# A change to a kernel

A Trainium2 kernel in raw Bass. Each change is traced through the code before it is run; then its result is given, and at the end why.

## The inputs

From the reference program:

~~~python
kernel_name = 'mk_xattn_ffn_d1_seqx_r4_3cb367'
~~~

The reference program's inputs, by name, type and shape:

~~~text
x: float32 [4, 1024, 256]
ctx_768: float32 [4, 77, 192]
mask_BxS2_bf1: bool [4, 77]
L0_xattn_Wq: float32 [256, 256]
L0_xattn_Wk: float32 [192, 256]
L0_xattn_Wv: float32 [192, 256]
L0_xattn_Wo: float32 [256, 256]
L0_ffn_shared_up: float32 [1024, 256]
L0_ffn_shared_gate: float32 [1024, 256]
L0_ffn_shared_down: float32 [256, 1024]
L0_ffn_routed_up: float32 [7, 1024, 256]
L0_ffn_routed_gate: float32 [7, 1024, 256]
L0_ffn_routed_down: float32 [7, 256, 1024]
L0_ffn_router_w: float32 [7, 256]
~~~

## The kernel

This version passes the check below. Parts that the changes do not touch are left out, as marked.

~~~python
import concourse.bass as bass
from concourse import mybir
from contextlib import ExitStack
F32 = mybir.dt.float32
F32R = mybir.dt.float32r
I32 = mybir.dt.int32
U8 = mybir.dt.uint8
BF16 = mybir.dt.bfloat16
ACT = mybir.ActivationFunctionType
ALU = mybir.AluOpType
AX = mybir.AxisListType
P = 128
B, N, D = 4, 1024, 256
M, DC = 77, 192
H, HD = 16, 16
F, E = 1024, 7
TOK = B * N
TILES = TOK // P
TPB_LOG = 3
KT = D // P
HH = H // 2
SC = HH * M
CH = -(-SC // P)
SP_ = CH * P
VW = HD + 1
FIRST_HEAD = [c * P // M for c in range(CH)]
HEADS_IN = [min(HH - 1, (c * P + P - 1) // M) - c * P // M + 1 for c in range(CH)]
HMAX = max(HEADS_IN)
BLK = 256
NBLK = TOK // BLK
FT = F // P
WCOLS = 3 * KT * F
EPS_LN = 1e-5
EPS_TOP = 1e-9
UNROLL = 4
LX = 3
PIECE = WCOLS // TILES
WCH = 1024
NW = WCOLS // WCH
CONST_LOADS, CTX_LOADS = 9, 8
def cut(o, n):
    return slice(o, o + n)
def bc(ap, axis, n):
    a = ap.unsqueeze(axis)
    return a.to_broadcast([n if k == axis else s for k, s in enumerate(a.shape)])
def program(nc, x, ctx_t, mask, mask_t, wq, wk, wv, wo, router, experts, ident, head_sel, val_sel, upper,
            expert_no, token_no, pads, out):
    xn2_d = nc.dram_tensor("xn2_d", (TOK + P, D), F32, kind="Internal").ap()
    x1_d = nc.dram_tensor("x1_d", (TOK, D), F32, kind="Internal").ap()
    val_d = nc.dram_tensor("val_d", (B, H * M, VW), F32, kind="Internal").ap()
    table_d = nc.dram_tensor("table_d", (E * TOK, 2), I32, kind="Internal").ap()
    with ExitStack() as stack:
        def sb(name, shape, dt=F32):
            return stack.enter_context(nc.sbuf_tensor(name, shape, dt))
        def sem(name):
            return stack.enter_context(nc.semaphore(name))
        def sems(name, n):
            return [sem(f"{name}{k}") for k in range(n)]
# ... lines 59 to 65 left out
        taken = {"A": 0, "B": 0}
        def part(phase, *shape):
            n = 1
            for k in shape:
                n *= k
            o = taken[phase]
            taken[phase] = o + n
            assert taken[phase] <= 5 * FT * P
            ap = arena[:, cut(o, n)]
            if len(shape) == 2:
                ap = ap.rearrange("p (a b) -> p a b", a=shape[0])
            return ap
# ... lines 78 to 96 left out
        attT = sb("attT", [P, KT, P])
# ... lines 98 to 100 left out
        logits = sb("logits", [P, TILES, E])
# ... lines 102 to 104 left out
        ones_b = sb("ones_b", [P, P], BF16)
        masks_b = sb("masks_b", [P, TILES, E], BF16)
        before_b = sb("before_b", [P, TILES, E], BF16)
        total_b = sb("total_b", [P, E], BF16)
        expert_s = sb("expert_s", [P, 2, E])
        token_s = sb("token_s", [P, TILES + 1], I32)
        pay = sb("pay", [P, 2, TILES, 2], I32)
# ... lines 112 to 114 left out
        def route_part(k):
            return keys_f[:, cut(k * TILES * E, TILES * E)].rearrange("p (t e) -> p t e", e=E)
        def route_col(k):
            return keys_f[:, cut(6 * TILES * E + k * TILES, TILES)]
        r_prob, r_sel, r_one, r_two, r_sum, r_pos = (route_part(k) for k in range(6))
        r_a, r_p1, r_p2, r_b, r_w = (route_col(k) for k in range(5))
# ... lines 121 to 129 left out
        ps = stack.enter_context(nc.psum_tensor("ps", [P, 8, 512], F32))
        S0, T0, T1, M1, M2 = 0, 4, 5, 6, 7
        XT_BANK, GATE, UP, Y_BANK, RANK = 0, 1, 3, 5, 7
# ... lines 133 to 153 left out
        pe_xt, pe_qp, pe_ot, pe_wo, pe_x2t, pe_r = (sem(n) for n in ("pe_xt", "pe_qp", "pe_ot", "pe_wo", "pe_x2t", "pe_r"))
        pe_s, pe_eta, pe_etb, pe_pv = (sems(n, 2) for n in ("pe_s", "pe_eta", "pe_etb", "pe_pv"))
        ac_xnt, ac_qt, ac_ont, ac_x2t = (sem(n) for n in ("ac_xnt", "ac_qt", "ac_ont", "ac_x2t"))
# ... lines 157 to 159 left out
        dv_shifted, ac_route, dv_masks, pe_rank, dv_pos, dv_counts, st_table = (sem(n) for n in ("dv_shifted", "ac_route", "dv_masks", "pe_rank", "dv_pos", "dv_counts", "st_table"))
        b_xin, b_x1, b_out, b_gather, b_slots_g, b_slots_s, b_add = (sem(n) for n in ("b_xin", "b_x1", "b_out", "b_gather", "b_slots_g", "b_slots_s", "b_add"))
        b_t, b_xhi, b_xlo, b_y, b_ysb = (sem(n) for n in ("b_t", "b_xhi", "b_xlo", "b_y", "b_ysb"))
        b_g, b_u, b_silu, b_h, b_hhi, b_hlo = (sems(n, 4) for n in ("b_g", "b_u", "b_silu", "b_h", "b_hhi", "b_hlo"))
        ld_raw, b_whi, b_wlo = sem("ld_raw"), sem("b_whi"), sem("b_wlo")
        waited = {name: sem(f"{name}_waited") for name in ("DVE", "Pool", "SP")}
        block = stack.enter_context(nc.Block())
        def phase_a(eng, step, first, last, with_batch=False):
            batch = lambda f: [f] if with_batch else []
            lo, hi = UNROLL, TILES - UNROLL
            for i in range(first, lo):
                step(i % UNROLL, lambda o, i=i: 0 <= i + o < TILES, lambda o, i=i: i + o, *batch(lambda o, i=i: (i + o) >> TPB_LOG))
            with eng.Fori(lo // UNROLL, hi // UNROLL) as u:
                t = u * UNROLL
                at = {o: eng.snap(t + o, min_val=lo + o, max_val=hi - UNROLL + o)
                      for o in range(-LX - 1, 2 * UNROLL)}
                if with_batch:
                    of_body = eng.snap(u >> 1, min_val=0, max_val=B - 1)
                    before = eng.snap((t - 1) >> TPB_LOG, min_val=0, max_val=B - 1)
                    batches = {-1: before, **{o: of_body for o in range(UNROLL)}}
                for j in range(UNROLL):
                    step(j, lambda o: True, lambda o, j=j: at[j + o], *batch(lambda o, j=j: batches[j + o]))
            for i in range(hi, last + 1):
                step(i % UNROLL, lambda o, i=i: 0 <= i + o < TILES, lambda o, i=i: i + o, *batch(lambda o, i=i: (i + o) >> TPB_LOG))
        def uses(tile, slot, ring):
            return ((tile - slot) >> (ring.bit_length() - 1)) + 1
        def routed(eng, begin, new_expert, finish):
            g = eng.alloc_register(f"{eng.engine.name}_g")
            def next_block(e, b, was, now):
                n = eng.snap(g, min_val=NBLK + 1, max_val=(E + 1) * NBLK - 1)
                begin(e, b, n, was, now)
                eng.reg_add(g, g, 1)
            def blocks(e, par):
                n = eng.value_load(counts[0:1, 0, bass.ds(e, 1)], min_val=1, max_val=NBLK)
                with eng.Fori(0, 5) as q:
                    with eng.If(q * 3 + 1 < n):
                        with eng.Fori(0, 3) as j:
                            b = eng.snap(q * 3 + j + 1, min_val=1, max_val=NBLK - 1)
                            with eng.If(b < n):
                                next_block(e, b, par, par)
                            eng.nop()
                    eng.nop()
            eng.wait_ge(dv_counts, 1)
            begin(0, 0, NBLK, 0, 1)
            eng.reg_mov(g, NBLK + 1)
            if new_expert:
                new_expert(0, 1, None)
            blocks(0, 1)
            with eng.Fori(0, (E - 1) // 2) as v:
                v = eng.snap(v, min_val=0, max_val=(E - 1) // 2 - 1)
                for k in range(2):
                    e = eng.snap(v * 2 + (1 + k), min_val=1 + k, max_val=E - 2 + k)
                    next_block(e, 0, 1 - k, k)
                    if new_expert:
                        new_expert(e, k, v)
                    blocks(e, k)
            finish(eng.snap(g, min_val=NBLK + E, max_val=(E + 1) * NBLK))
        def apart(eng):
            eng.sem_inc(waited[eng.engine.name], 1)
        def rows(ap, r, n=2):
            return ap[bass.ds(r, n * P), :].rearrange("(t p) d -> p t d", p=P)
        @block.sync
        def _(sp):
# ... lines 223 to 266 left out
            sp.wait_ge(po_wlo, TILES)
            sp.dma_start(raw[:], experts[1]).then_inc(ld_raw, 16)
            sp.wait_ge(b_t, 1)
            sp.dma_start(xin[:], rows(xn2_d, BLK)).then_inc(b_xin, 16)
# ... lines 271 to 278 left out
            sp.dma_start(rows(out, (NBLK - 2) * BLK), y[:]).then_inc(b_out, 16)
            sp.dma_start(x1b[:], rows(x1_d, (NBLK - 1) * BLK)).then_inc(b_x1, 16)
            last_row = sp.alloc_register("sp_last_row")
            def begin(e, b, g, was, now):
                if isinstance(g, int):
                    sp.wait_ge(st_table, 16 * 2 * TILES)
                    sp.dma_start(slots_g[:], rows(table_d, 0)).then_inc(b_slots_g, 16)
                    sp.wait_ge(b_ysb, NBLK)
                    sp.dma_start(rows(out, (NBLK - 1) * BLK), y[:]).then_inc(b_out, 16)
                    sp.reg_mov(last_row, 0)
                    return
                row = sp.snap(e * TOK + b * BLK, min_val=BLK, max_val=E * TOK - BLK)
                sp.wait_ge(b_gather, (g - NBLK) * 32)
                sp.dma_start(slots_g[:], rows(table_d, row)).then_inc(b_slots_g, 16)
                end(g)
                sp.reg_mov(last_row, row)
            def end(g):
                before = sp.snap(last_row, min_val=0, max_val=E * TOK - BLK)
                sp.wait_ge(b_add, (g - NBLK) * 32)
                sp.dma_start(slots_s[:], rows(table_d, before)).then_inc(b_slots_s, 16)
            def finish(g):
                end(g)
                sp.wait_ge(b_out, 16 * NBLK)
                sp.wait_ge(b_add, (g - NBLK) * 32 + 32)
                apart(sp)
            routed(sp, begin, None, finish)
        @block.gpsimd
        def _(po):
            def deviation(mv, s_eps, s_pow, s_dev, n):
                po.tensor_scalar(mv[:, 1:2], mv[:, 1:2], EPS_LN, None, ALU.add).then_inc(s_eps, 1)
                po.wait_ge(s_eps, n)
                po.tensor_tensor(mv[:, 1:2], mv[:, 1:2], power[:], ALU.pow).then_inc(s_pow, 1)
                po.wait_ge(s_pow, n)
                apart(po)
                po.tensor_scalar(mv[:, 2:3], mv[:, 0:1], mv[:, 1:2], -1.0, ALU.mult, ALU.mult).then_inc(s_dev, 1)
# ... lines 314 to 316 left out
            def step(s, has, tile):
# ... lines 318 to 325 left out
                if has(-2):
# ... lines 327 to 331 left out
                    po.tensor_tensor(w_lo[0][:, bass.ds(o, PIECE)], raw[:, bass.ds(o, PIECE)],
                                     w_hi[0][:, bass.ds(o, PIECE)].bitcast(F32), ALU.subtract).then_inc(po_wlo, 1)
            phase_a(po, step, -2, TILES + 1)
            po.wait_ge(dv_pos, 1)
            po.wait_ge(ld_pads, 16)
            for t in range(TILES):
                for k in range(2):
                    po.indirect_dma_start(out=table_d, out_offset=bass.IndirectOffsetOnAxis(ap=pos[:, k, t:t + 1], axis=0),
                                          in_=pay[:, k, t, :], in_offset=None).then_inc(st_table, 16)
            def begin(e, b, g, was, now):
                r = g - NBLK
                po.wait_ge(b_slots_g, r * 16 + 16)
                po.wait_ge(b_t, g)
                apart(po)
                for t in range(2):
                    po.indirect_dma_start(out=xin[:, t, :], out_offset=None, in_=xn2_d,
                                          in_offset=bass.IndirectOffsetOnAxis(ap=slots_g[:, t, 0:1], axis=0)).then_inc(b_gather, 16)
                if not isinstance(g, int):
                    add(g)
            def add(g):
                r = g - NBLK
                po.wait_ge(b_ysb, g)
                for t in range(2):
                    po.wait_ge(b_add, r * 32 + 16 * t)
                    apart(po)
                    po.indirect_dma_start(out=out, out_offset=bass.IndirectOffsetOnAxis(ap=slots_s[:, t, 0:1], axis=0),
                                          in_=y[:, t, :], in_offset=None, compute_op=ALU.add).then_inc(b_add, 16)
            def first_expert(e, par, v):
                if v is None:
                    po.wait_ge(b_out, 16 * NBLK)
                    po.wait_ge(st_zero, 32)
                    for t in range(2):
                        if t:
                            po.wait_ge(b_add, 16)
                        po.indirect_dma_start(out=out, out_offset=bass.IndirectOffsetOnAxis(ap=token_s[:, TILES:TILES + 1], axis=0),
                                              in_=zero[:], in_offset=None, compute_op=ALU.add).then_inc(b_add, 16)
            routed(po, begin, first_expert, add)
        @block.tensor
        def _(pe):
# ... lines 371 to 384 left out
            def transpose_probs(half):
                for c in range(CH):
                    bank, col = (T0, c * P) if c < 3 else (T1, (c - 3) * P)
                    i = nc.tensor.transpose(ps[:, bank, cut(col, P)], prob[:, half, cut(c * P, P)], ident_s[:])
                    if c == 2:
                        i.then_inc(pe_eta[half], 1)
                i.then_inc(pe_etb[half], 1)
            def attend(half, batch):
                for c in range(CH):
                    n = HEADS_IN[c] * VW
                    i = mm(ps[:, M2, cut((half * HH + FIRST_HEAD[c]) * VW, n)], probT[:, half, cut(c * P, P)],
                           vals[:, batch, half, cut(c * HMAX * VW, n)] if isinstance(batch, int) else
                           vals[:, bass.ds(batch, 1), half, cut(c * HMAX * VW, n)],
                           start=half == 0 and c == 0, stop=half == 1 and c == CH - 1, skip_group_check=True)
                i.then_inc(pe_pv[half], 1)
            def score(half, batch):
                for q in range(2):
                    n = SC // 2
                    i = mm(ps[:, S0 + 2 * half + q, 0:n], qT[:, half, :],
                           keys[:, batch, half, cut(q * n, n)] if isinstance(batch, int) else
                           keys[:, bass.ds(batch, 1), half, cut(q * n, n)], start=True, stop=True)
                i.then_inc(pe_s[half], 1)
            def transpose_rows(dst, src):
                for k in range(KT):
                    i = nc.tensor.transpose(dst[:, cut(k * P, P)], src[:, cut(k * P, P)], ident_s[:])
                return i
# ... lines 411 to 479 left out
            def transpose_block(g, wait):
                wait()
                if not (isinstance(g, int) and g == 0):
                    pe.wait_ge(b_xlo, g)
                for k in range(KT):
                    for t in range(2):
                        i = nc.tensor.transpose(ps[:, XT_BANK, cut(k * BLK + t * P, P)], xin[:, t, cut(k * P, P)], ident_s[:])
                i.then_inc(b_t, 1)
            def down(g, par):
                if not (isinstance(g, int) and g == 1):
                    pe.wait_ge(b_ysb, g - 1)
                for p in range(4):
                    pe.wait_ge(b_hhi[p], g)
                    pe.wait_ge(b_hlo[p], g)
                    for t in range(2):
                        for f in (2 * p, 2 * p + 1):
                            o = 2 * KT * F + f * D
                            for n, (a, w) in enumerate(((hid_hi, w_hi), (hid_lo, w_hi), (hid_hi, w_lo))):
                                i = mm(ps[:, Y_BANK + t, 0:D], a[:, f, cut(t * P, P)], w[par][:, cut(o, D)],
                                       start=f == 0 and n == 0, stop=f == FT - 1 and n == 2)
                i.then_inc(b_y, 1)
            def gate_up(g, par):
                pe.wait_ge(b_xlo, g + 1)
                for p in range(4):
                    if p >= 2:
                        pe.wait_ge(b_h[p - 2], g + 1)
                    for m, (bank, ready) in enumerate(((GATE + p % 2, b_g[p]), (UP + p % 2, b_u[p]))):
                        for f in range(2):
                            for k in range(KT):
                                o = (m * KT + k) * F + (2 * p + f) * P
                                for n, (w, a) in enumerate(((w_hi, xT_hi), (w_hi, xT_lo), (w_lo, xT_hi))):
                                    i = mm(ps[:, bank, cut(f * BLK, BLK)], w[par][:, cut(o, P)], a[:, k, :],
                                           start=k == 0 and n == 0, stop=k == KT - 1 and n == 2)
                        i.then_inc(ready, 1)
            def shared(g):
                transpose_block(g, lambda: pe.wait_ge(b_xin, g * 16 + 16))
                if not (isinstance(g, int) and g == 0):
                    down(g, 0)
                gate_up(g, 0)
            pe.wait_ge(po_wlo, TILES)
            shared(0)
            shared(1)
            pe.wait_ge(dv_masks, 1)
            mm(ps[:, RANK, 0:TILES * E], upper_s[:], masks_b[:].rearrange("p t e -> p (t e)"), start=True, stop=False)
            mm(ps[:, RANK, 0:TILES * E], ones_b[:], before_b[:].rearrange("p t e -> p (t e)"), start=False, stop=True)
            mm(ps[:, RANK, cut(TILES * E, E)], ones_b[:], total_b[:], start=True, stop=True).then_inc(pe_rank, 1)
            with pe.Fori(2, NBLK) as g:
                shared(pe.snap(g, min_val=2, max_val=NBLK - 1))
            def begin(e, b, g, was, now):
                transpose_block(g, lambda: pe.wait_ge(b_gather, (g - NBLK) * 32 + 32))
                down(g, was)
                if isinstance(b, int):
                    pe.wait_ge(b_wlo, (e + 1) * NW)
                gate_up(g, now)
            routed(pe, begin, None, lambda g: down(g, 1))
        @block.scalar
        def _(ac):
            for dst, src in ((ctx_s[:, 0, :], ctx_t[0:P, :]), (ctx_s[0:DC - P, 1, :], ctx_t[P:DC, :]),
# ... lines 538 to 540 left out
                             (mask_k[0:M, :], mask_t)):
                ac.dma_start(dst, src).then_inc(ld_ctx, 16)
            def copy(dst, src):
                return nc.scalar.activation(dst, src, ACT.Copy)
            def soften(half, n):
                ac.wait_ge(dv_sub[half], n)
                nc.scalar.activation(prob[:, half, 0:SC], prob[:, half, 0:SC], ACT.Exp, scale=HD ** -0.5).then_inc(ac_exp[half], 1)
            def probs_a(half, n):
                ac.wait_ge(pe_eta[half], n)
                copy(probT[:, half, 0:3 * P], ps[:, T0, 0:3 * P]).then_inc(ac_eta[half], 1)
            def normalise(dst, src, mv):
                return nc.scalar.activation(dst, src, ACT.Identity, bias=mv[:, 2:3], scale=mv[:, 1:2])
            def step(s, has, tile):
                if has(-1):
                    probs_a(1, tile(-1) + 1)
                if has(-LX):
                    ac.wait_ge(pe_x2t, tile(-LX) + 1)
                    copy(xn2T[:].rearrange("p k n -> p (k n)"), ps[:, M1, 0:D]).then_inc(ac_x2t, 1)
                if has(1):
                    ac.wait_ge(pe_xt, tile(1) + 1)
                    copy(xnT[:].rearrange("p k n -> p (k n)"), ps[:, M1, 0:D]).then_inc(ac_xnt, 1)
                if has(0):
                    soften(0, tile(0) + 1)
                if has(1):
                    ac.wait_ge(pe_qp, tile(1) + 1)
                    copy(qT[:].rearrange("p k n -> p (k n)"), ps[:, M1, D:2 * D]).then_inc(ac_qt, 1)
                if has(-2):
                    ac.wait_ge(po_dev2, tile(-2) + 1)
                    if has(-4):
                        ac.wait_ge(pe_x2t, tile(-4) + 1)
                        ac.wait_ge(st_xn2[s % 2], uses(tile(-4), s % 2, 2) * 16)
                    normalise(xn2[:, s % 2, :], x1[:, s % 2, :], mv2[:, s % 2, :]).then_inc(ac_xn2, 1)
                if has(-1):
                    ac.wait_ge(pe_ot, tile(-1) + 1)
                    copy(attT[:].rearrange("p k n -> p (k n)"), ps[:, T1, D:2 * D]).then_inc(ac_ont, 1)
                if has(0):
                    soften(1, tile(0) + 1)
                    probs_a(0, tile(0) + 1)
                if has(2):
                    ac.wait_ge(po_dev1, tile(2) + 1)
                    if has(0):
                        ac.wait_ge(pe_xt, tile(0) + 1)
                    normalise(xn[:, s % 2, :], xa[:, (s + 2) % UNROLL, :], mv1[:, s % 2, :]).then_inc(ac_xn, 1)
            phase_a(ac, step, -2, TILES + LX - 1)
            def act_block(g):
                ac.wait_ge(b_t, g + 1)
                copy(xT_hi[:].rearrange("p k n -> p (k n)"), ps[:, XT_BANK, :]).then_inc(b_xhi, 1)
                def high(p):
                    ac.wait_ge(b_h[p], g + 1)
                    copy(hid_hi[:, cut(2 * p, 2), :], hid[:, cut(2 * p, 2), :]).then_inc(b_hhi[p], 1)
                for p in range(4):
                    ac.wait_ge(b_g[p], g + 1)
                    if p >= 2:
                        ac.wait_ge(b_h[p - 2], g + 1)
                    nc.scalar.activation(gate[:, p % 2, :], ps[:, GATE + p % 2, :], ACT.Silu).then_inc(b_silu[p], 1)
                    if p:
                        high(p - 1)
                high(3)
            def high_weights(at, par):
                ac.wait_ge(ld_raw, at * 16)
                for c in range(NW):
                    copy(w_hi[par][:, cut(c * WCH, WCH)], raw[:, cut(c * WCH, WCH)]).then_inc(b_whi, 1)
            def load_raw(at):
                ac.wait_ge(b_wlo, (at - 1) * NW)
                if not isinstance(at, int):
                    at = nc.s_assert_within(at, 0, E, skip_runtime_bounds_check_because="the last body's load is left out")
                ac.dma_start(raw[:], experts[bass.ds(at, 1)].rearrange("a p n -> p (a n)")).then_inc(ld_raw, 16)
            act_block(0)
            high_weights(1, 1)
            load_raw(2)
            ac.wait_ge(dv_shifted, 1)
            nc.scalar.activation(r_prob, r_prob, ACT.Exp).then_inc(ac_route, 1)
            with ac.Fori(1, NBLK) as g:
                act_block(ac.snap(g, min_val=1, max_val=NBLK - 1))
            def new_expert(e, par, v):
                if v is None:
                    high_weights(e + 2, 1 - par)
                    load_raw(e + 3)
                elif par == 0:
                    high_weights(e + 2, 1)
                    with ac.If(v < 2):
                        load_raw(e + 3)
                    ac.nop()
                else:
                    with ac.If(v < 2):
                        high_weights(e + 2, 0)
                        load_raw(e + 3)
                    ac.nop()
            routed(ac, lambda e, b, g, was, now: act_block(g), new_expert, lambda g: None)
        @block.vector
        def _(dv):
            V = nc.vector
            links = [0]
            def link(i):
                links[0] += 1
                i.then_inc(dv_link, 1)
                dv.wait_ge(dv_link, links[0])
# ... lines 638 to 642 left out
            def key_values():
                dv.wait_ge(ld_ctx, 16 * CTX_LOADS)
                V.tensor_copy(keep_k[0:M], mask_k[0:M])
                link(V.tensor_copy(keep, mask_s[:]))
                V.tensor_scalar(drop, keep, -1.0, 1.0, ALU.mult, ALU.add)
                link(V.tensor_reduce(count, keep.rearrange("p (b k) -> p b k", b=B), AX.X, ALU.add))
                V.tensor_scalar(some, count, 1.0, None, ALU.min)
                link(V.tensor_scalar(count, count, 1.0, None, ALU.max))
                V.reciprocal(rcount, count)
                link(V.tensor_scalar(none, some, -1.0, 1.0, ALU.mult, ALU.add))
                link(V.tensor_tensor(keep_v[0:M], keep_k[0:M], none[0:M], ALU.max))
                dv.wait_ge(pe_keys, 1)
                for h in range(KT):
                    link(V.tensor_tensor(keys_m, ps[:, h, 0:B * M], keep, ALU.mult))
                    per_batch = keys_m.rearrange("p (b k) -> p b k", b=B)
                    link(V.tensor_reduce(ksum, per_batch, AX.X, ALU.add))
                    link(V.tensor_tensor(kmean, ksum, rcount, ALU.mult))
                    link(V.tensor_tensor(fill.rearrange("p (b k) -> p b k", b=B), drop.rearrange("p (b k) -> p b k", b=B),
                                         bc(kmean, 2, M), ALU.mult))
                    link(V.tensor_tensor(keys_m, keys_m, fill, ALU.add))
                    for b in range(B):
                        i = V.tensor_tensor(keys[:, b, h, :].rearrange("p (h k) -> p h k", h=HH),
                                            bc(keys_m[:, cut(b * M, M)], 1, HH), bc(head_s[:], 2, M), ALU.mult)
                    link(i)
                V.tensor_copy(scratch[:, 63:64], kmean[:, 0:1]).then_inc(dv_keys, 1)
                dv.wait_ge(pe_vals, 1)
                for b in range(B):
                    by_head = val_x[0:M, b, :].rearrange("k (h c) -> k h c", h=H)
                    V.tensor_scalar(by_head[:, :, 0:HD], ps[0:M, 2 + b, 0:D].rearrange("k (h c) -> k h c", h=H),
                                    keep_v[0:M, b:b + 1], None, ALU.mult)
                    i = V.tensor_copy(by_head[:, :, HD], keep_v[0:M, b:b + 1].to_broadcast([M, H]))
                i.then_inc(dv_valx, 1)
            def chunk_values():
                dv.wait_ge(ld_valc, 16 * B * KT * 2)
                for b in range(B):
                    for h in range(KT):
                        i = V.tensor_tensor(vals[:, b, h, :].rearrange("p (c j w) -> p c j w", c=CH, j=HMAX),
                                            bc(val_c[:, b, h], 2, HMAX), bc(valsel_s[:], 3, VW), ALU.mult)
                i.then_inc(dv_vals, 1)
            def norm_stats(src, stat, mv, s_bn, s_ag, n):
                V.bn_stats(stat, src).then_inc(s_bn, 1)
                dv.wait_ge(s_bn, n)
                apart(dv)
                V.bn_aggr(mv[:, 0:2], stat).then_inc(s_ag, 1)
# ... lines 687 to 694 left out
            def probs_b(half, n):
                dv.wait_ge(pe_etb[half], n)
                V.tensor_copy(probT[:, half, 3 * P:], ps[:, T1, 0:2 * P]).then_inc(dv_etb[half], 1)
            def step(s, has, tile):
# ... lines 699 to 720 left out
                if has(-1):
                    heads = ps[:, M2, 0:H * VW].rearrange("p (h c) -> p h c", h=H)
                    dv.wait_ge(pe_pv[1], tile(-1) + 1)
                    V.reciprocal(rsum[:], heads[:, :, HD]).then_inc(dv_rc, 1)
                    dv.wait_ge(dv_rc, tile(-1) + 1)
                    V.tensor_tensor(att[:].rearrange("p (h c) -> p h c", h=H), heads[:, :, 0:HD],
                                    bc(rsum[:], 2, HD), ALU.mult).then_inc(dv_norm, 1)
                if has(2):
                    n = tile(2) + 1
# ... lines 730 to 738 left out
            key_values()
            chunk_values()
            phase_a(dv, step, 0, TILES + LX)
            def block_of(g, finish):
                dv.wait_ge(b_xhi, g + 1)
                V.tensor_tensor(xT_lo[:].rearrange("p k n -> p (k n)"), ps[:, XT_BANK, :],
                                xT_hi[:].rearrange("p k n -> p (k n)").bitcast(F32), ALU.subtract).then_inc(b_xlo, 1)
                if finish:
                    finish(g)
                def low(p):
                    dv.wait_ge(b_hhi[p], g + 1)
                    pair = cut(2 * p, 2)
                    V.tensor_tensor(hid_lo[:, pair, :], hid[:, pair, :], hid_hi[:, pair, :].bitcast(F32),
                                    ALU.subtract).then_inc(b_hlo[p], 1)
                for p in range(4):
                    dv.wait_ge(b_silu[p], g + 1)
                    dv.wait_ge(b_u[p], g + 1)
                    V.tensor_tensor(hid[:, cut(2 * p, 2), :].rearrange("p f n -> p (f n)"), gate[:, p % 2, :],
                                    ps[:, UP + p % 2, :], ALU.mult).then_inc(b_h[p], 1)
                    if p:
                        low(p - 1)
                low(3)
            def end_shared(g):
                dv.wait_ge(b_y, g)
                dv.wait_ge(b_x1, g * 16)
                if not (isinstance(g, int) and g == 1):
                    dv.wait_ge(b_out, g * 16 - 16)
                V.tensor_tensor(y, ps[:, cut(Y_BANK, 2), 0:D], x1b, ALU.add).then_inc(b_ysb, 1)
            def end_routed(g):
                dv.wait_ge(b_y, g)
                dv.wait_ge(b_slots_s, (g - NBLK) * 16)
                dv.wait_ge(b_add, (g - NBLK) * 32)
                for t in range(2):
                    i = V.tensor_scalar(y[:, t, :], ps[:, Y_BANK + t, 0:D], slots_s[:, t, 1:2].bitcast(F32), None, ALU.mult)
                i.then_inc(b_ysb, 1)
            def low_weights(at, par):
                for c in range(NW):
                    dv.wait_ge(b_whi, (at - 1) * NW + c + 1)
                    V.tensor_tensor(w_lo[par][:, cut(c * WCH, WCH)], raw[:, cut(c * WCH, WCH)],
                                    w_hi[par][:, cut(c * WCH, WCH)].bitcast(F32), ALU.subtract).then_inc(b_wlo, 1)
            def choose():
                rank = bc(expert_s[:, 1, :], 1, TILES)
                link(V.tensor_reduce(r_a, logits[:], AX.X, ALU.max))
                V.tensor_tensor(r_prob, logits[:], bc(r_a, 2, E), ALU.subtract).then_inc(dv_shifted, 1)
                dv.wait_ge(ac_route, 1)
                link(V.tensor_reduce(r_a, r_prob, AX.X, ALU.add))
                link(V.reciprocal(r_b, r_a))
                link(V.tensor_tensor(r_prob, r_prob, bc(r_b, 2, E), ALU.mult))
                for top, one in ((r_p1, r_one), (r_p2, r_two)):
                    link(V.tensor_reduce(top, r_prob, AX.X, ALU.max))
                    link(V.tensor_tensor(r_sel, r_prob, bc(top, 2, E), ALU.is_equal))
                    link(V.tensor_tensor(r_sel, r_sel, rank, ALU.mult))
                    link(V.tensor_reduce(r_a, r_sel, AX.X, ALU.max))
                    link(V.tensor_tensor(one, rank, bc(r_a, 2, E), ALU.is_equal))
                    if one is r_one:
                        link(V.scalar_tensor_tensor(r_prob, one, -2.0, r_prob, ALU.mult, ALU.add))
                link(V.tensor_tensor(r_a, r_p1, r_p2, ALU.add))
                link(V.tensor_scalar(r_a, r_a, EPS_TOP, None, ALU.add))
                link(V.reciprocal(r_b, r_a))
                for k, top in enumerate((r_p1, r_p2)):
                    V.tensor_tensor(pay[:, k, :, 1].bitcast(F32), top, r_b, ALU.mult)
                    V.tensor_copy(pay[:, k, :, 0], token_s[:, 0:TILES])
                link(V.tensor_tensor(masks_b[:], r_one, r_two, ALU.add))
                for e in range(E):
                    i = V.tensor_tensor_scan(r_sum[:, :, e], ones_b[:, 0:TILES], masks_b[:, :, e], 0.0, ALU.mult, ALU.add)
                link(i)
                V.tensor_copy(total_b[:], r_sum[:, TILES - 1, :])
                V.tensor_tensor(before_b[:], r_sum, masks_b[:], ALU.subtract).then_inc(dv_masks, 1)
            def place():
                dv.wait_ge(pe_rank, 1)
                link(V.tensor_tensor(r_pos, ps[:, RANK, 0:TILES * E].rearrange("p (t e) -> p t e", e=E),
                                     bc(expert_s[:, 0, :], 1, TILES), ALU.add))
                for k, one in enumerate((r_one, r_two)):
                    link(V.tensor_tensor(r_sel, r_pos, one, ALU.mult))
                    link(V.tensor_reduce(r_a, r_sel, AX.X, ALU.add))
                    link(V.tensor_copy(pos[:, k, :], r_a))
                link(V.tensor_scalar(counts[0:1, 1, 0:E], ps[0:1, RANK, cut(TILES * E, E)], float(BLK - 1), None, ALU.add))
                link(V.tensor_single_scalar(counts[0:1, 2, 0:E], counts[0:1, 1, 0:E], BLK.bit_length() - 1, ALU.arith_shift_right))
                V.tensor_scalar(counts[0:1, 0, 0:E], counts[0:1, 2, 0:E], 1, None, ALU.max).then_inc(dv_counts, 1)
                V.tensor_copy(r_a[:, 0:1], r_b[:, 0:1]).then_inc(dv_pos, 1)
            block_of(0, None)
            low_weights(1, 1)
            choose()
            block_of(1, end_shared)
            place()
            with dv.Fori(2, NBLK) as g:
                block_of(dv.snap(g, min_val=2, max_val=NBLK - 1), end_shared)
            def begin(e, b, g, was, now):
                block_of(g, end_shared if isinstance(g, int) else end_routed)
            def new_expert(e, par, v):
                if v is None:
                    low_weights(e + 2, 0)
                    dv.wait_ge(b_out, 16 * NBLK)
                elif par == 0:
                    low_weights(e + 2, 1)
                else:
                    with dv.If(v < 2):
                        low_weights(e + 2, 0)
                    dv.nop()
            routed(dv, begin, new_expert, end_routed)
def kernel(**inputs):
    import numpy as np
    import concourse.bacc as bacc
    from concourse.bass_utils import run_bass_kernel_spmd
    def rows_on_partitions(w):
        return w.reshape(-1, P, w.shape[-1]).transpose(1, 0, 2)
    def expert(gate, up, down):
        return np.concatenate([rows_on_partitions(w.T).reshape(P, -1) for w in (gate, up, down)], axis=1)
    i = {k: np.asarray(v) for k, v in inputs.items()}
    experts = [expert(i["L0_ffn_shared_gate"], i["L0_ffn_shared_up"], i["L0_ffn_shared_down"])]
    experts += [expert(i["L0_ffn_routed_gate"][e], i["L0_ffn_routed_up"][e], i["L0_ffn_routed_down"][e]) for e in range(E)]
    row = np.arange(SP_).reshape(CH, P)
    slot = np.arange(E * TOK)
    arrays = {
        "x": i["x"].reshape(TOK, D),
        "ctx_t": i["ctx_768"].reshape(B * M, DC).T,
        "mask": i["mask_BxS2_bf1"].view(np.uint8),
        "mask_t": i["mask_BxS2_bf1"].view(np.uint8).T,
        "wq": rows_on_partitions(i["L0_xattn_Wq"]),
        "wk": i["L0_xattn_Wk"],
        "wv": i["L0_xattn_Wv"],
        "wo": rows_on_partitions(i["L0_xattn_Wo"]),
        "router": rows_on_partitions(i["L0_ffn_router_w"].T),
        "experts": np.stack(experts),
        "ident": np.eye(P, dtype=np.float32),
        "head_sel": (np.arange(P)[:, None] // HD == np.arange(HH)).astype(np.float32),
        "val_sel": np.stack([((row // M - np.array(FIRST_HEAD)[:, None] == j) & (row < SC)).T for j in range(HMAX)],
                            axis=2).astype(np.float32),
        "upper": (np.arange(P)[:, None] < np.arange(P)).astype(np.float32),
        "expert_no": np.broadcast_to(np.stack([np.arange(E) * TOK, E - np.arange(E)]), (P, 2, E)).astype(np.float32),
        "token_no": (np.arange(TILES + 1) * P + np.arange(P)[:, None]).astype(np.int32),
        "pads": np.stack([TOK + slot % P, 0 * slot], axis=1).astype(np.int32),
    }
    nc = bacc.Bacc("TRN2", target_bir_lowering=False, num_devices=1)
    feeds, args = {}, []
    for name, a in arrays.items():
        feeds[f"in_{name}"] = np.ascontiguousarray(a)
        args.append(nc.dram_tensor(f"in_{name}", a.shape, mybir.dt.from_np(a.dtype), kind="ExternalInput").ap())
    args.append(nc.dram_tensor("out_rows", (TOK + P, D), F32, kind="ExternalOutput").ap())
    program(nc, *args)
    result = run_bass_kernel_spmd(nc, [feeds], core_ids=[0])
    return result.results[0]["out_rows"][:TOK].reshape(B, N, D)
~~~

## The check

Each version is built for the chip and then run in the instruction-level simulator with its race detector on. The run must end, and the outputs must be finite and agree with the reference within bounds. A version can fail by a data race, a semaphore race, a deadlock, NaN or inf, wrong values, a read of memory that it has not written, or a refusal by the build. The simulator fills memory that was never written with NaN and refuses most reads of bytes that still belong to an earlier tile.

## Change 1, to the kernel above

~~~diff
--- before.py
+++ after.py
@@ -37,7 +37,9 @@
 PIECE = WCOLS // TILES
 WCH = 1024
 NW = WCOLS // WCH
+GU_CHUNKS = 2 * KT * F // WCH
 CONST_LOADS, CTX_LOADS = 9, 8
+ROUTE_AT = 3
 def cut(o, n):
     return slice(o, o + n)
 def bc(ap, axis, n):
@@ -185,9 +187,9 @@
             return ((tile - slot) >> (ring.bit_length() - 1)) + 1
         def routed(eng, begin, new_expert, finish):
             g = eng.alloc_register(f"{eng.engine.name}_g")
-            def next_block(e, b, was, now):
+            def next_block(e, b, was, now, v=None):
                 n = eng.snap(g, min_val=NBLK + 1, max_val=(E + 1) * NBLK - 1)
-                begin(e, b, n, was, now)
+                begin(e, b, n, was, now, v)
                 eng.reg_add(g, g, 1)
             def blocks(e, par):
                 n = eng.value_load(counts[0:1, 0, bass.ds(e, 1)], min_val=1, max_val=NBLK)
@@ -200,7 +202,7 @@
                             eng.nop()
                     eng.nop()
             eng.wait_ge(dv_counts, 1)
-            begin(0, 0, NBLK, 0, 1)
+            begin(0, 0, NBLK, 0, 1, None)
             eng.reg_mov(g, NBLK + 1)
             if new_expert:
                 new_expert(0, 1, None)
@@ -209,7 +211,7 @@
                 v = eng.snap(v, min_val=0, max_val=(E - 1) // 2 - 1)
                 for k in range(2):
                     e = eng.snap(v * 2 + (1 + k), min_val=1 + k, max_val=E - 2 + k)
-                    next_block(e, 0, 1 - k, k)
+                    next_block(e, 0, 1 - k, k, v)
                     if new_expert:
                         new_expert(e, k, v)
                     blocks(e, k)
@@ -279,7 +281,7 @@
             sp.dma_start(rows(out, (NBLK - 2) * BLK), y[:]).then_inc(b_out, 16)
             sp.dma_start(x1b[:], rows(x1_d, (NBLK - 1) * BLK)).then_inc(b_x1, 16)
             last_row = sp.alloc_register("sp_last_row")
-            def begin(e, b, g, was, now):
+            def begin(e, b, g, was, now, v):
                 if isinstance(g, int):
                     sp.wait_ge(st_table, 16 * 2 * TILES)
                     sp.dma_start(slots_g[:], rows(table_d, 0)).then_inc(b_slots_g, 16)
@@ -338,7 +340,7 @@
                 for k in range(2):
                     po.indirect_dma_start(out=table_d, out_offset=bass.IndirectOffsetOnAxis(ap=pos[:, k, t:t + 1], axis=0),
                                           in_=pay[:, k, t, :], in_offset=None).then_inc(st_table, 16)
-            def begin(e, b, g, was, now):
+            def begin(e, b, g, was, now, v):
                 r = g - NBLK
                 po.wait_ge(b_slots_g, r * 16 + 16)
                 po.wait_ge(b_t, g)
@@ -517,15 +519,16 @@
                     down(g, 0)
                 gate_up(g, 0)
             pe.wait_ge(po_wlo, TILES)
-            shared(0)
-            shared(1)
+            for g in range(ROUTE_AT):
+                shared(g)
             pe.wait_ge(dv_masks, 1)
             mm(ps[:, RANK, 0:TILES * E], upper_s[:], masks_b[:].rearrange("p t e -> p (t e)"), start=True, stop=False)
             mm(ps[:, RANK, 0:TILES * E], ones_b[:], before_b[:].rearrange("p t e -> p (t e)"), start=False, stop=True)
             mm(ps[:, RANK, cut(TILES * E, E)], ones_b[:], total_b[:], start=True, stop=True).then_inc(pe_rank, 1)
-            with pe.Fori(2, NBLK) as g:
-                shared(pe.snap(g, min_val=2, max_val=NBLK - 1))
-            def begin(e, b, g, was, now):
+            shared(ROUTE_AT)
+            with pe.Fori(ROUTE_AT + 1, NBLK) as g:
+                shared(pe.snap(g, min_val=ROUTE_AT + 1, max_val=NBLK - 1))
+            def begin(e, b, g, was, now, v):
                 transpose_block(g, lambda: pe.wait_ge(b_gather, (g - NBLK) * 32 + 32))
                 down(g, was)
                 if isinstance(b, int):
@@ -564,15 +567,15 @@
                 if has(1):
                     ac.wait_ge(pe_qp, tile(1) + 1)
                     copy(qT[:].rearrange("p k n -> p (k n)"), ps[:, M1, D:2 * D]).then_inc(ac_qt, 1)
+                if has(-1):
+                    ac.wait_ge(pe_ot, tile(-1) + 1)
+                    copy(attT[:].rearrange("p k n -> p (k n)"), ps[:, T1, D:2 * D]).then_inc(ac_ont, 1)
                 if has(-2):
                     ac.wait_ge(po_dev2, tile(-2) + 1)
                     if has(-4):
                         ac.wait_ge(pe_x2t, tile(-4) + 1)
                         ac.wait_ge(st_xn2[s % 2], uses(tile(-4), s % 2, 2) * 16)
                     normalise(xn2[:, s % 2, :], x1[:, s % 2, :], mv2[:, s % 2, :]).then_inc(ac_xn2, 1)
-                if has(-1):
-                    ac.wait_ge(pe_ot, tile(-1) + 1)
-                    copy(attT[:].rearrange("p k n -> p (k n)"), ps[:, T1, D:2 * D]).then_inc(ac_ont, 1)
                 if has(0):
                     soften(1, tile(0) + 1)
                     probs_a(0, tile(0) + 1)
@@ -582,9 +585,11 @@
                         ac.wait_ge(pe_xt, tile(0) + 1)
                     normalise(xn[:, s % 2, :], xa[:, (s + 2) % UNROLL, :], mv1[:, s % 2, :]).then_inc(ac_xn, 1)
             phase_a(ac, step, -2, TILES + LX - 1)
-            def act_block(g):
+            def act_block(g, early=None, late=None):
                 ac.wait_ge(b_t, g + 1)
                 copy(xT_hi[:].rearrange("p k n -> p (k n)"), ps[:, XT_BANK, :]).then_inc(b_xhi, 1)
+                if early:
+                    early()
                 def high(p):
                     ac.wait_ge(b_h[p], g + 1)
                     copy(hid_hi[:, cut(2 * p, 2), :], hid[:, cut(2 * p, 2), :]).then_inc(b_hhi[p], 1)
@@ -595,38 +600,59 @@
                     nc.scalar.activation(gate[:, p % 2, :], ps[:, GATE + p % 2, :], ACT.Silu).then_inc(b_silu[p], 1)
                     if p:
                         high(p - 1)
+                    if late:
+                        late(p)
                 high(3)
-            def high_weights(at, par):
-                ac.wait_ge(ld_raw, at * 16)
-                for c in range(NW):
+            def high_weights(par, chunks):
+                for c in chunks:
                     copy(w_hi[par][:, cut(c * WCH, WCH)], raw[:, cut(c * WCH, WCH)]).then_inc(b_whi, 1)
             def load_raw(at):
                 ac.wait_ge(b_wlo, (at - 1) * NW)
                 if not isinstance(at, int):
                     at = nc.s_assert_within(at, 0, E, skip_runtime_bounds_check_because="the last body's load is left out")
                 ac.dma_start(raw[:], experts[bass.ds(at, 1)].rearrange("a p n -> p (a n)")).then_inc(ld_raw, 16)
-            act_block(0)
-            high_weights(1, 1)
+            def soften_routes(p):
+                if p == 0:
+                    ac.wait_ge(dv_shifted, 1)
+                    nc.scalar.activation(r_prob, r_prob, ACT.Exp).then_inc(ac_route, 1)
+            def first_weights():
+                ac.wait_ge(ld_raw, 16)
+                high_weights(1, range(NW))
+            act_block(0, late=soften_routes)
+            act_block(1)
+            act_block(2, early=first_weights)
             load_raw(2)
-            ac.wait_ge(dv_shifted, 1)
-            nc.scalar.activation(r_prob, r_prob, ACT.Exp).then_inc(ac_route, 1)
-            with ac.Fori(1, NBLK) as g:
-                act_block(ac.snap(g, min_val=1, max_val=NBLK - 1))
-            def new_expert(e, par, v):
+            with ac.Fori(ROUTE_AT, NBLK) as g:
+                act_block(ac.snap(g, min_val=ROUTE_AT, max_val=NBLK - 1))
+            def begin(e, b, g, was, now, v):
+                if not (isinstance(b, int) and b == 0):
+                    return act_block(g)
+                unless_last = v is not None and now == 0
+                def guarded(part):
+                    if unless_last:
+                        with ac.If(v < (E - 1) // 2 - 1):
+                            part()
+                        ac.nop()
+                    else:
+                        part()
+                def early():
+                    ac.wait_ge(ld_raw, (e + 2) * 16)
+                    ac.wait_ge(b_u[3], g)
+                    high_weights(was, range(GU_CHUNKS))
+                def late(p):
+                    if p == 1:
+                        def part():
+                            ac.wait_ge(b_y, g)
+                            high_weights(was, range(GU_CHUNKS, NW))
+                        guarded(part)
+                act_block(g, early=lambda: guarded(early), late=late)
                 if v is None:
-                    high_weights(e + 2, 1 - par)
                     load_raw(e + 3)
-                elif par == 0:
-                    high_weights(e + 2, 1)
-                    with ac.If(v < 2):
+                else:
+                    with ac.If(v < (E - 1) // 2 - 1):
                         load_raw(e + 3)
                     ac.nop()
-                else:
-                    with ac.If(v < 2):
-                        high_weights(e + 2, 0)
-                        load_raw(e + 3)
-                    ac.nop()
-            routed(ac, lambda e, b, g, was, now: act_block(g), new_expert, lambda g: None)
+            routed(ac, begin, None, lambda g: None)
         @block.vector
         def _(dv):
             V = nc.vector
@@ -739,10 +765,12 @@
             key_values()
             chunk_values()
             phase_a(dv, step, 0, TILES + LX)
-            def block_of(g, finish):
+            def block_of(g, finish, early=None, late=None):
                 dv.wait_ge(b_xhi, g + 1)
                 V.tensor_tensor(xT_lo[:].rearrange("p k n -> p (k n)"), ps[:, XT_BANK, :],
                                 xT_hi[:].rearrange("p k n -> p (k n)").bitcast(F32), ALU.subtract).then_inc(b_xlo, 1)
+                if early:
+                    early()
                 if finish:
                     finish(g)
                 def low(p):
@@ -757,6 +785,8 @@
                                     ps[:, UP + p % 2, :], ALU.mult).then_inc(b_h[p], 1)
                     if p:
                         low(p - 1)
+                    if late:
+                        late(p)
                 low(3)
             def end_shared(g):
                 dv.wait_ge(b_y, g)
@@ -771,39 +801,47 @@
                 for t in range(2):
                     i = V.tensor_scalar(y[:, t, :], ps[:, Y_BANK + t, 0:D], slots_s[:, t, 1:2].bitcast(F32), None, ALU.mult)
                 i.then_inc(b_ysb, 1)
-            def low_weights(at, par):
-                for c in range(NW):
+            def low_weights(at, par, chunks):
+                for c in chunks:
                     dv.wait_ge(b_whi, (at - 1) * NW + c + 1)
                     V.tensor_tensor(w_lo[par][:, cut(c * WCH, WCH)], raw[:, cut(c * WCH, WCH)],
                                     w_hi[par][:, cut(c * WCH, WCH)].bitcast(F32), ALU.subtract).then_inc(b_wlo, 1)
-            def choose():
-                rank = bc(expert_s[:, 1, :], 1, TILES)
-                link(V.tensor_reduce(r_a, logits[:], AX.X, ALU.max))
-                V.tensor_tensor(r_prob, logits[:], bc(r_a, 2, E), ALU.subtract).then_inc(dv_shifted, 1)
-                dv.wait_ge(ac_route, 1)
-                link(V.tensor_reduce(r_a, r_prob, AX.X, ALU.add))
-                link(V.reciprocal(r_b, r_a))
-                link(V.tensor_tensor(r_prob, r_prob, bc(r_b, 2, E), ALU.mult))
-                for top, one in ((r_p1, r_one), (r_p2, r_two)):
-                    link(V.tensor_reduce(top, r_prob, AX.X, ALU.max))
-                    link(V.tensor_tensor(r_sel, r_prob, bc(top, 2, E), ALU.is_equal))
-                    link(V.tensor_tensor(r_sel, r_sel, rank, ALU.mult))
-                    link(V.tensor_reduce(r_a, r_sel, AX.X, ALU.max))
-                    link(V.tensor_tensor(one, rank, bc(r_a, 2, E), ALU.is_equal))
-                    if one is r_one:
-                        link(V.scalar_tensor_tensor(r_prob, one, -2.0, r_prob, ALU.mult, ALU.add))
-                link(V.tensor_tensor(r_a, r_p1, r_p2, ALU.add))
-                link(V.tensor_scalar(r_a, r_a, EPS_TOP, None, ALU.add))
-                link(V.reciprocal(r_b, r_a))
-                for k, top in enumerate((r_p1, r_p2)):
-                    V.tensor_tensor(pay[:, k, :, 1].bitcast(F32), top, r_b, ALU.mult)
-                    V.tensor_copy(pay[:, k, :, 0], token_s[:, 0:TILES])
-                link(V.tensor_tensor(masks_b[:], r_one, r_two, ALU.add))
-                for e in range(E):
-                    i = V.tensor_tensor_scan(r_sum[:, :, e], ones_b[:, 0:TILES], masks_b[:, :, e], 0.0, ALU.mult, ALU.add)
-                link(i)
-                V.tensor_copy(total_b[:], r_sum[:, TILES - 1, :])
-                V.tensor_tensor(before_b[:], r_sum, masks_b[:], ALU.subtract).then_inc(dv_masks, 1)
+            rank = bc(expert_s[:, 1, :], 1, TILES)
+            def best(top, one):
+                link(V.tensor_reduce(top, r_prob, AX.X, ALU.max))
+                link(V.tensor_tensor(r_sel, r_prob, bc(top, 2, E), ALU.is_equal))
+                link(V.tensor_tensor(r_sel, r_sel, rank, ALU.mult))
+                link(V.tensor_reduce(r_a, r_sel, AX.X, ALU.max))
+                link(V.tensor_tensor(one, rank, bc(r_a, 2, E), ALU.is_equal))
+            def choose_first(p):
+                if p == 0:
+                    link(V.tensor_reduce(r_a, logits[:], AX.X, ALU.max))
+                    V.tensor_tensor(r_prob, logits[:], bc(r_a, 2, E), ALU.subtract).then_inc(dv_shifted, 1)
+                if p == 2:
+                    dv.wait_ge(ac_route, 1)
+                    link(V.tensor_reduce(r_a, r_prob, AX.X, ALU.add))
+                    link(V.reciprocal(r_b, r_a))
+                    link(V.tensor_tensor(r_prob, r_prob, bc(r_b, 2, E), ALU.mult))
+                if p == 3:
+                    best(r_p1, r_one)
+            def choose_second(p):
+                if p == 0:
+                    link(V.scalar_tensor_tensor(r_prob, r_one, -2.0, r_prob, ALU.mult, ALU.add))
+                    best(r_p2, r_two)
+                if p == 1:
+                    link(V.tensor_tensor(r_a, r_p1, r_p2, ALU.add))
+                    link(V.tensor_scalar(r_a, r_a, EPS_TOP, None, ALU.add))
+                    link(V.reciprocal(r_b, r_a))
+                    for k, top in enumerate((r_p1, r_p2)):
+                        V.tensor_tensor(pay[:, k, :, 1].bitcast(F32), top, r_b, ALU.mult)
+                        V.tensor_copy(pay[:, k, :, 0], token_s[:, 0:TILES])
+                    link(V.tensor_tensor(masks_b[:], r_one, r_two, ALU.add))
+                if p == 2:
+                    for e in range(E):
+                        i = V.tensor_tensor_scan(r_sum[:, :, e], ones_b[:, 0:TILES], masks_b[:, :, e], 0.0, ALU.mult, ALU.add)
+                    link(i)
+                    V.tensor_copy(total_b[:], r_sum[:, TILES - 1, :])
+                    V.tensor_tensor(before_b[:], r_sum, masks_b[:], ALU.subtract).then_inc(dv_masks, 1)
             def place():
                 dv.wait_ge(pe_rank, 1)
                 link(V.tensor_tensor(r_pos, ps[:, RANK, 0:TILES * E].rearrange("p (t e) -> p t e", e=E),
@@ -816,25 +854,32 @@
                 link(V.tensor_single_scalar(counts[0:1, 2, 0:E], counts[0:1, 1, 0:E], BLK.bit_length() - 1, ALU.arith_shift_right))
                 V.tensor_scalar(counts[0:1, 0, 0:E], counts[0:1, 2, 0:E], 1, None, ALU.max).then_inc(dv_counts, 1)
                 V.tensor_copy(r_a[:, 0:1], r_b[:, 0:1]).then_inc(dv_pos, 1)
-            block_of(0, None)
-            low_weights(1, 1)
-            choose()
-            block_of(1, end_shared)
-            place()
-            with dv.Fori(2, NBLK) as g:
-                block_of(dv.snap(g, min_val=2, max_val=NBLK - 1), end_shared)
-            def begin(e, b, g, was, now):
-                block_of(g, end_shared if isinstance(g, int) else end_routed)
+            block_of(0, None, late=choose_first)
+            block_of(1, end_shared, late=choose_second)
+            block_of(2, end_shared, early=lambda: low_weights(1, 1, range(GU_CHUNKS)),
+                     late=lambda p: low_weights(1, 1, range(GU_CHUNKS, NW)) if p == 1 else None)
+            block_of(ROUTE_AT, end_shared, early=place)
+            with dv.Fori(ROUTE_AT + 1, NBLK) as g:
+                block_of(dv.snap(g, min_val=ROUTE_AT + 1, max_val=NBLK - 1), end_shared)
+            def begin(e, b, g, was, now, v):
+                finish = end_shared if isinstance(g, int) else end_routed
+                if not (isinstance(b, int) and b == 0):
+                    return block_of(g, finish)
+                unless_last = v is not None and now == 0
+                def guarded(part):
+                    if unless_last:
+                        with dv.If(v < (E - 1) // 2 - 1):
+                            part()
+                        dv.nop()
+                    else:
+                        part()
+                def late(p):
+                    if p == 1:
+                        guarded(lambda: low_weights(e + 2, was, range(GU_CHUNKS, NW)))
+                block_of(g, finish, early=lambda: guarded(lambda: low_weights(e + 2, was, range(GU_CHUNKS))), late=late)
             def new_expert(e, par, v):
                 if v is None:
-                    low_weights(e + 2, 0)
                     dv.wait_ge(b_out, 16 * NBLK)
-                elif par == 0:
-                    low_weights(e + 2, 1)
-                else:
-                    with dv.If(v < 2):
-                        low_weights(e + 2, 0)
-                    dv.nop()
             routed(dv, begin, new_expert, end_routed)
 def kernel(**inputs):
     import numpy as np
~~~

### Trace

1. The diff, hunk by hunk.
   - Constants: `GU_CHUNKS = 2 * KT * F // WCH` and `ROUTE_AT = 3`.
   - `routed`: `begin` takes an extra `v`, and `next_block` passes it on. SP and Pool `begin` change only in signature.
   - PE: `shared(0..2)`, then the rank matmuls into bank 7, then `shared(3)`, with the loop starting at 4.
   - ACT phase A: the `attT` copy moves ahead of the `xn2` normalise.
   - ACT phase B: `act_block` gets `early` and `late`. `high_weights` takes chunks. The route Exp moves into block 0 and expert 1's high weights into block 2. Later weight splits go into each expert's first block, under `guarded`.
   - DVE: `block_of` gets `early` and `late`, `low_weights` takes chunks, `choose` is cut in pieces over blocks 0 and 1, `place` moves to block 3, and the routed weight splits are guarded.
   - Among the semaphores touched: `b_whi`, `b_wlo`, `ld_raw`, `dv_shifted`, `ac_route`, `dv_masks`, `pe_rank`, `dv_counts`, `dv_pos`.

2. Constants. WCOLS = 3*2*1024 = 6144, so NW = 6 and GU_CHUNKS = 4096/1024 = 4. `gate_up` reads columns `(m * KT + k) * F + ...`, all below 4096. `down` reads from `2 * KT * F` = 4096. Chunks 0..3 are therefore exactly the gate/up part and chunks 4..5 the down part.

3. Phase A swap. Can ACT now wait on `pe_ot` for tile t-1 while PE needs `xn2` of tile t-2 first? PE's step is left out. The x2T copy on ACT is at `has(-LX)` with LX = 3, so the transpose of xn2 for tile t-2 is consumed at the next step. `pe_ot` for t-1 depends on `dv_norm`, whose printed DVE lines need only `pe_pv[1]`. The printed lines show no cycle; the PE order itself is not visible.

4. Route Exp in block 0. DVE at p = 0 waits `b_silu[0]` and `b_u[0]`, increments `b_h[0]`, then runs `choose_first(0)`, which increments `dv_shifted`. ACT increments `b_silu[0]` before `soften_routes(0)` waits `dv_shifted` >= 1. DVE waits `ac_route` only at p = 2. ACT needs nothing later from DVE at that point, so there is no cycle. `r_prob` is written by DVE, then ACT, then DVE, with a semaphore at each handover.

5. Pieces of `choose`. `best(r_p1, r_one)` ends in a `link`, and `choose_second(0)` then reads `r_one` and `r_prob`. Its `scalar_tensor_tensor` used to run only inside `if one is r_one`, which is once; it still runs once, between the two `best` calls. `r_p1`, `r_p2` and `r_b` are written before `pay`. The scan reads `masks_b` after its link. Between pieces, the block instructions write `hid`, `hid_lo`, `y` and `xT_lo`, none of which is a route name. Where `keys_f` lies is left out, but the old order also used these names while block 1's PE and ACT work ran.

6. Rank. PE waits `dv_masks` after `shared(2)`. DVE sets it in block 1 at p = 2, which needs only PE's `gate_up(1)`. DVE's `place` runs in block 3 after `b_xhi` >= 4. That requires PE's transpose for block 3, issued after the rank matmuls, and `pe_rank` covers the read itself. Bank 7 is not among XT_BANK 0, GATE 1-2, UP 3-4 or Y 5-6. SP and Pool need `dv_pos` and the table only for routed work. The order holds.

7. Expert 1 weights. ACT in block 2 waits `ld_raw` >= 16 and does all six copies to `w_hi[1]`. DVE takes chunks 0..3 early and 4..5 after p = 1, so `b_wlo` reaches 6. `load_raw(2)` after `act_block(2)` waits `b_wlo` >= 6. DVE p = 0 and p = 1 need `b_silu` from ACT, which does not wait on `b_wlo` inside the block. Closed.

8. Routed, first trip: e = 0, g = 16, was = 0, now = 1, v None, unguarded. ACT early waits `ld_raw` >= 32 and `b_u[3]` >= 16. That is block 15's last UP group, and PE matmuls complete in order, so every gate/up read of `w[0]` is over. Late waits `b_y` >= 16, the down of block 15, which PE issues before `gate_up(16)`. `w[0]` is thus free for experts[2]. `load_raw(3)` waits `b_wlo` >= 12. PE's own wait is `b_wlo` >= (0+1)*6 = 6, already met. Does DVE's early split ahead of `finish` stall PE? PE's down of block 15 needs `b_hlo` from the previous block and `b_ysb` = 15, both past. It does not stall that `down`.

9. Middle trip, v = 0. At k = 0, `next_block(e, 0, 1 - k, k, v)` gives e = 1, was = 1, now = 0; `unless_last` is true, v < 2 holds, and experts[3] goes to parity 1. `b_wlo` becomes 18 and load 4 follows. At k = 1, e = 2, was = 0, now = 1: unguarded, experts[4] goes to parity 0, `b_wlo` becomes 24, and load 5 follows. Parities agree with PE's `gate_up(g, now)`, since weight index e+1 uses parity `now`.

10. v = 1: e = 3 splits experts[5] (30) and loads 6. e = 4 splits experts[6] (36) and loads 7. `ld_raw` reaches 7*16 = 112.

11. Last trip, v = 2. Which half has no successor? Experts has 8 entries, 0..7. For k = 0, e = 5 needs at = 7, which exists and is loaded. For k = 1, e = 6 would give at = 8, which does not exist. The old code ran `high_weights(e + 2, 1)` bare at par 0 and guarded it at par 1. The new condition is `unless_last = v is not None and now == 0`, and `now` equals k. So the guard falls on k = 0: with v = 2, `v < (E - 1) // 2 - 1` is 2 < 2, false, and the split of experts[7] is skipped on both ACT and DVE.

12. Consequence. `b_wlo` stays at 36. At e = 6, b = 0, PE executes `pe.wait_ge(b_wlo, (e + 1) * NW)`, which is 42. ACT at e = 6 is unguarded and waits `ld_raw` >= (6+2)*16 = 128, while only 112 can ever arrive because `load_raw(e + 3)` is off for v = 2. DVE at e = 6 waits `b_whi` >= 7*6+1 = 43, while it stands at 36. No other line still to run increments these three. PE, ACT and DVE all stop.

13. Could something excuse the wait? `v` is a snapped loop value and `now` a Python int, so the guard's side is fixed when the code is emitted. DVE uses the same condition, so neither engine supplies the missing chunks. The trip v = 2 runs for any data, since every expert's first block is unconditional.

14. Weighing. The route pieces, rank move and buffer releases close on printed waits. The hidden phase A order leaves a small doubt. The inverted last-trip guard is certain on every schedule and yields no earlier wrong data, since PE stops before using unsplit weights for e = 6. The forecast is a hang in the last expert's first block.

Verdict before the run: it deadlocks (chance of passing: 3 in 100).

### Result

The version deadlocked.

~~~text
DeadlockException: Deadlock detected!
simulate(): machine quiescent with 6 timeline(s) still parked — deadlock:
  Core 0: ACT waits for an instruction of its own.
  The program has branches, so an instruction said to be still to come may never run.
  Core 0: ACT is stuck at I-5000 (EventSemaphore, just before kernel.py:547): ld_raw (Sem215) is 112 and must be >= 128. ACT I-4910 (DMACopy, kernel.py:613) adds 16 on each pass of its loop, and ACT is stuck in that loop at I-5000; 1 more instruction would add to it.
  Core 0: PE is stuck at I-3937 (RegisterAlu, just before kernel.py:513): b_wlo (Sem217) is 36 and must be >= 42. DVE I-6042 (TensorTensor, kernel.py:807) adds 1 on each pass of its loop, and DVE is stuck in that loop at I-6209; 11 more instructions would add to it.
  Core 0: SP is stuck at I-6419 (FusedRegOps, just before kernel.py:300): b_add (Sem185) is 960 and must be >= 992. PL I-1215 (DMACopy, kernel.py:359) adds 16 on each pass of its loop, and PL is stuck in that loop at I-1325; 9 more instructions would add to it.
  Core 0: DVE is stuck at I-6209 (TensorTensor, kernel.py:807): b_whi (Sem216) is 36 and must be >= 43. ACT I-4862 (Activation, kernel.py:547) adds 1 on each pass of its loop, and ACT is stuck in that loop at I-5000; 11 more instructions would add to it.
  Core 0: PL is stuck at I-1325 (RegisterAlu, just before kernel.py:359): b_ysb (Sem190) is 45 and must be >= 46. DVE I-6068 (TensorScalarPtr, kernel.py:802) adds 1 on each pass of its loop, and DVE is stuck in that loop at I-6209; 4 more instructions would add to it.
~~~

## Trying a fix

Steps 11 and 12 found it: `now == 0` skips experts[7] at e = 5. PE lacks `b_wlo` 42 (36), ACT `ld_raw` 128 (112), DVE `b_whi` 43 (36); Pool and SP stall behind. Both `unless_last` lines must select `now == 1`, where experts[8] would be requested.

~~~diff
--- before.py
+++ after.py
@@ -628,5 +628,5 @@
                 if not (isinstance(b, int) and b == 0):
                     return act_block(g)
-                unless_last = v is not None and now == 0
+                unless_last = v is not None and now == 1
                 def guarded(part):
                     if unless_last:
@@ -866,5 +866,5 @@
                 if not (isinstance(b, int) and b == 0):
                     return block_of(g, finish)
-                unless_last = v is not None and now == 0
+                unless_last = v is not None and now == 1
                 def guarded(part):
                     if unless_last:
~~~

At v = 2, e = 5 now splits experts[7]: `ld_raw` 112 suffices, `b_whi` and `b_wlo` reach 42, and PE's last weight wait passes. At e = 6 both engines skip their parts. The first trip stays unguarded because `v` is None, and `load_raw` already stops after experts[7]. Buffer releases still rest on `b_u[3]` and `b_y`. What remains is a small risk of wrong values or a race in the tail that the hang hid. Chance of passing: 91 in 100.

The patched version passed the check.

The run confirms that both `unless_last` lines were at fault and that no further fault shows behind the hang; the patched version was not run on a chip. The patch cures the fault. It gives up nothing of the change: the split of experts[7] runs inside the first block of e = 5, and the skip falls where no source exists. Neither hunk was tested alone, and the code shows no third place.

## Why change 1 failed

The rule comes from the code: each `wait_ge` needs its increments, and a guard around a producer may skip it only where no later wait counts on it. Before the change, `new_expert` called `high_weights` and `low_weights` bare at `par == 0` and put them under `If(v < 2)` in the other half, so the last entry was still split. A chip would hang too, since the waits are real semaphore waits; this was not run on one.

The trace in hindsight. The forecast before the first run was right and so was its cause. Steps 11 and 12 decided it, and the message bears out their counts.

Step 9 says "Middle trip, v = 0"; v runs 0, 1, 2, so that is the first trip of the loop and the middle one is step 10's v = 1. Step 9's numbers (18 and 24, loads 4 and 5) recount correctly.

Step 6 says that the `dv_masks` increment in block 1 needs only PE's `gate_up(1)`. DVE also waits there for `b_xhi`, `b_silu` and `b_hhi` from ACT and, in `end_shared(1)`, for `b_y` and `b_x1`. No printed line makes any of these wait on `dv_masks`, so its conclusion stands.

Step 12 names PE, ACT and DVE; SP and Pool stopped as well.

Step 3 left the PE order open, since that step is left out. The failing run got past phase A, and the patched version keeps the swap and passed, so the simulator found no cycle or race there. The moved route and rank work is also in the patched version.

To carry over. When a producer that must be skipped near the end of a loop is moved and its guard rewritten, as here from after an expert's first block into that block, trace the last loop trip for each half of the body: check that the skipped half is the one whose source does not exist, and that each later wait still gets its count.
